# A change to a kernel

A Trainium2 kernel in Tile for eight cores. Each change is traced through the code before it is run; then its result is given, and at the end why.

## The inputs

From the reference program:

~~~python
kernel_name = 'mk_xattn_ffn_d1_seqx_r8_b32f87'
~~~

The reference program's inputs, by name, type and shape, before any split over the cores:

~~~text
x: bfloat16 [16, 128, 256]
ctx_2048: bfloat16 [16, 128, 256]
L0_xattn_time_decay: bfloat16 [256]
L0_xattn_time_first: bfloat16 [256]
L0_ffn_Wg: bfloat16 [16, 256]
L0_ffn_W1: bfloat16 [16, 176, 256]
L0_ffn_W3: bfloat16 [16, 176, 256]
L0_ffn_W2: bfloat16 [16, 256, 176]
L0_ffn_Ws1: bfloat16 [352, 256]
L0_ffn_Ws3: bfloat16 [352, 256]
L0_ffn_Ws2: bfloat16 [256, 352]
~~~

## The kernel

This version passes the check below.

~~~python
import concourse.bass as bass
import concourse.tile as tile
from concourse import mybir
from concourse.masks import make_identity
F32 = mybir.dt.float32
BF16 = mybir.dt.bfloat16
U32 = mybir.dt.uint32
ALU = mybir.AluOpType
ACT = mybir.ActivationFunctionType
AX = mybir.AxisListType
EIGHT = ("core_a", "core_b", "hbm")
GROUPS = [list(range(8))]
CLAMP = 2.0e17
def input_shard_spec():
    return {
        "x": (EIGHT, None, None),
        "ctx_2048": (EIGHT, None, None),
        "L0_ffn_W1": (EIGHT, None, None),
        "L0_ffn_W3": (EIGHT, None, None),
        "L0_ffn_W2": (EIGHT, None, None),
        "L0_ffn_Ws1": (EIGHT, None),
        "L0_ffn_Ws3": (EIGHT, None),
        "L0_ffn_Ws2": (None, EIGHT),
    }
def kernel(tc, ins, outs):
    nc = tc.nc
    with (
        tc.sbuf_pool(name="const", bufs=1) as const,
        tc.sbuf_pool(name="hp", bufs=3) as hp,
        tc.psum_pool(name="ph", bufs=2) as ph,
        tc.psum_pool(name="pm", bufs=2) as pm,
        tc.psum_pool(name="pacc", bufs=2) as pacc,
        tc.manual_schedule(),
    ):
        body(tc, nc, ins, outs[0], const, hp, ph, pm, pacc)
def body(tc, nc, ins, out, const, hp, ph, pm, pacc):
    V, S, G, T = nc.vector, nc.scalar, nc.gpsimd, nc.tensor
    x, ctx = ins["x"], ins["ctx_2048"]
    def sb(shape, dt, name):
        return const.tile(shape, dt, name=name)
    def sb2(shape, dt, name):
        return [const.tile(shape, dt, name=f"{name}{b}") for b in range(2)]
    xt = sb2([128, 256], BF16, "xt")
    ct = sb2([128, 256], BF16, "ct")
    wn = [sb([128, 3, 256], BF16, "w1n"), sb([128, 3, 256], BF16, "w3n")]
    wsn = [sb([44, 256], BF16, "ws1n"), sb([44, 256], BF16, "ws3n")]
    w2n = sb([128, 2, 396], BF16, "w2n")
    ws2 = sb([128, 2, 44], BF16, "ws2")
    tdf = sb([128, 2, 2], BF16, "tdf")
    wgn = sb([16, 256], BF16, "wgn")
    flat = [ins[n].rearrange("e i d -> (e i) d") for n in ("L0_ffn_W1", "L0_ffn_W3")]
    nc.sync.dma_start(out=xt[0][:], in_=x[0])
    for w in range(2):
        nc.scalar.dma_start(out=wn[w][:, 0:2, :], in_=flat[w][0:256].rearrange("(t p) d -> p t d", p=128))
    S.preload_act_table_set("natural_log_exp_and_others")
    with nc.allow_non_contiguous_dma("small vectors"):
        G.dma_start(out=tdf[:, 0, :], in_=ins["L0_xattn_time_decay"].rearrange("(h p) -> p h", p=128))
    nc.sync.dma_start(out=xt[1][:], in_=x[1])
    nc.sync.dma_start(out=ct[0][:], in_=ctx[0])
    for w in range(2):
        nc.sync.dma_start(out=wn[w][0:96, 2, :], in_=flat[w][256:352])
    nc.sync.dma_start(out=wsn[0][:], in_=ins["L0_ffn_Ws1"][:])
    nc.sync.dma_start(out=wsn[1][:], in_=ins["L0_ffn_Ws3"][:])
    nc.sync.dma_start(out=ct[1][:], in_=ctx[1])
    nc.sync.dma_start(out=w2n[:, :, 0:176], in_=ins["L0_ffn_W2"][0].rearrange("(k p) i -> p k i", p=128))
    nc.sync.dma_start(out=w2n[:, :, 192:368], in_=ins["L0_ffn_W2"][1].rearrange("(k p) i -> p k i", p=128))
    with nc.allow_non_contiguous_dma("small vectors"):
        nc.sync.dma_start(out=ws2[:], in_=ins["L0_ffn_Ws2"].rearrange("(k p) i -> p k i", p=128))
    nc.sync.dma_start(out=wgn[:], in_=ins["L0_ffn_Wg"][:])
    wl = [sb([128, 512], BF16, "wl0"), sb([128, 512], BF16, "wl1"), sb([128, 560], BF16, "wl2")]
    w2l = [sb([128, 512], BF16, "w2l0"), sb([128, 256], BF16, "w2l1")]
    d2l = sb([12, 256], BF16, "d2l")
    g13 = [sb([128, 8, 512], BF16, "g13a"), sb([128, 8, 512], BF16, "g13b"), sb([128, 8, 560], BF16, "g13c")]
    g2 = [sb([128, 8, 512], BF16, "g2a"), sb([128, 8, 256], BF16, "g2b")]
    gd = sb([96, 256], BF16, "gd")
    every = [sb([128, 8, 256], BF16, "every0"), sb([128, 8, 128], BF16, "every1"), sb([128, 8, 128], BF16, "every2")]
    pieces = [(g13[0], wl[0]), (g13[1], wl[1]), (g13[2], wl[2]), (g2[0], w2l[0]), (g2[1], w2l[1]), (gd, d2l)]
    epst = sb([128, 1], F32, "epst")
    G.memset(epst[:], 1e-5)
    idf = sb([128, 128], F32, "idf")
    make_identity(nc, idf[:])
    idb = sb([128, 128], BF16, "idb")
    G.tensor_copy(idb[:], idf[:])
    with nc.allow_non_contiguous_dma("small vectors"):
        G.dma_start(out=tdf[:, 1, :], in_=ins["L0_xattn_time_first"].rearrange("(h p) -> p h", p=128))
    with tc.collective(
        replica_groups=GROUPS, shared_outs=[p[0][:] for p in pieces] + [e[:] for e in every], sems=9
    ) as cc:
        rest(tc, nc, out, cc, locals())
def rest(tc, nc, out, cc, env):
    const, hp, ph, pm, pacc = (env[k] for k in ("const", "hp", "ph", "pm", "pacc"))
    V, S, G, T, sb, sb2 = (env[k] for k in ("V", "S", "G", "T", "sb", "sb2"))
    xt, ct, wn, wsn, w2n, ws2, tdf, wgn = (env[k] for k in ("xt", "ct", "wn", "wsn", "w2n", "ws2", "tdf", "wgn"))
    wl, w2l, d2l, g13, g2, gd, every, pieces = (env[k] for k in ("wl", "w2l", "d2l", "g13", "g2", "gd", "every", "pieces"))
    epst, idf, idb = (env[k] for k in ("epst", "idf", "idb"))
    neghalf = sb([128, 1], F32, "neghalf")
    G.memset(neghalf[:], -0.5)
    g8 = sb([128, 2, 8], F32, "g8")
    dl = sb2([128, 2, 128], F32, "dl")
    E = sb2([128, 2, 128], BF16, "E")
    A = sb2([128, 2, 128], F32, "A")
    B = sb2([128, 2, 128], F32, "B")
    for b in range(2):
        G.memset(dl[b][:, :, 0:1], 0.0)
        G.memset(E[b][:, :, 0:1], 1.0)
        G.memset(A[b][:, :, 0:1], 0.0)
        G.memset(B[b][:, :, 0:1], 0.0)
    G.memset(g8[:], -3.0e38)
    iota4 = sb([128, 16, 4], F32, "iota4")
    G.iota(iota4[:], pattern=[[1, 16], [0, 4]], base=0, channel_multiplier=0, allow_small_or_imprecise_dtypes=True)
    st = sb2([128, 6], F32, "st")
    mv = sb2([128, 2], F32, "mv")
    rs = sb2([128, 1], F32, "rs")
    kt = sb2([128, 256], F32, "kt")
    v = sb2([128, 2, 128], BF16, "v")
    wv = sb([128, 2], F32, "wv")
    nwv = sb([128, 2], F32, "nwv")
    uv = sb([128, 2], F32, "uv")
    kp = [None, None]
    vp = [None, None]
    wlv = [t[:, 0:512].rearrange("p (k w c) -> p k w c", k=2, w=2) for t in wl]
    wld = wl[2][:, 512:560].rearrange("p (k w c) -> p k w c", k=2, w=2)
    for b in range(2):
        V.bn_stats(st[b][:], xt[b][:])
        V.bn_aggr(mv[b][:], st[b][:])
        S.activation(rs[b][:], mv[b][:, 1:2], ACT.Ln, bias=epst[:])
        S.activation(rs[b][:], rs[b][:], ACT.Exp, scale=-0.5)
        V.tensor_scalar(kt[b][:], xt[b][:], mv[b][:, 0:1], rs[b][:], ALU.subtract, ALU.mult)
        if b == 0:
            S.activation(nwv[:], tdf[:, 0, :], ACT.Exp)
    V.tensor_scalar(wv[:], nwv[:], -1.0, None, ALU.mult)
    V.tensor_copy(uv[:], tdf[:, 1, :])
    def centre(b):
        kp[b] = pacc.tile([128, 2, 128], F32, name="kp", tag="acc")
        for h in range(2):
            T.transpose(kp[b][:, h, :], kt[b][:, h * 128 : (h + 1) * 128], idf[:])
    def vtrans(b):
        vp[b] = pm.tile([128, 2, 128], BF16, name="vp", tag="m")
        for h in range(2):
            T.transpose(vp[b][:, h, :], ct[b][:, h * 128 : (h + 1) * 128], idb[:])
    pwa = ph.tile([128, 2, 2, 256], BF16, name="pwa", tag="h1")
    pwb = ph.tile([128, 2, 2, 140], BF16, name="pwb", tag="h3")
    for t in range(2):
        for w in range(2):
            for k in range(2):
                T.transpose(pwa[:, k, w, t * 128 : (t + 1) * 128], wn[w][:, t, k * 128 : (k + 1) * 128], idb[:])
        if t == 0:
            centre(0)
    S.copy(wlv[0], pwa[:, :, :, 0:128])
    vtrans(0)
    centre(1)
    for w in range(2):
        for k in range(2):
            T.transpose(pwb[:, k, w, 0:96], wn[w][0:96, 2, k * 128 : (k + 1) * 128], idb[0:96, 0:96])
            T.transpose(pwb[:, k, w, 96:140], wsn[w][:, k * 128 : (k + 1) * 128], idb[0:44, 0:44])
    vtrans(1)
    wgt = sb([128, 2, 16], F32, "wgt")
    S.copy(v[0][:], vp[0][:])
    S.copy(wlv[1][:, :, :, 0:48], pwa[:, :, :, 128:176])
    S.copy(wlv[1][:, :, :, 64:128], pwa[:, :, :, 176:240])
    S.copy(wlv[1][:, :, :, 48:64], pwb[:, :, :, 96:112])
    sent = [0]
    def send(n):
        for _ in range(n):
            i = sent[0]
            sent[0] += 1
            dst, src = pieces[i]
            pat = "R p f -> S p R f" if i < 5 else "R p f -> S (R p) f"
            inc = cc.remote_dma_broadcast_einops(dst[:], src[:], remote_sem=cc.sems[i], repeat=pat)
            cc.wait_inc(cc.sems[i], inc, acquire=[dst[:]])
    send(1)
    P = sb2([128, 2, 128], F32, "P")
    X1 = sb2([128, 2, 128], BF16, "X1")
    X2 = sb2([128, 2, 128], BF16, "X2")
    e2v = sb2([128, 2, 128], BF16, "e2v")
    Ev = sb2([128, 2, 128], F32, "Ev")
    D = sb2([128, 2, 128], F32, "D")
    y = sb2([128, 2, 128], F32, "y")
    yp = [None, None]
    x1 = sb2([128, 256], F32, "x1")
    xn = sb2([128, 256], F32, "xn")
    xnt = sb2([128, 2, 128], BF16, "xnt")
    xnf = sb2([128, 2, 128], F32, "xnf")
    def wkv_max(b):
        for h in range(2):
            V.tensor_tensor_scan(P[b][:, h, :], wv[:, h : h + 1].to_broadcast([128, 128]), kp[b][:, h, :], -1.0e38, ALU.add, ALU.max)
        for h in range(2):
            V.tensor_tensor(dl[b][:, h, 1:], kp[b][:, h, 1:], P[b][:, h, :-1], ALU.subtract)
    def wkv_exp(b, which):
        for i in which:
            for h in range(2):
                if i == 0:
                    S.activation(X2[b][:, h, :], dl[b][:, h, :], ACT.Exp, bias=nwv[:, h : h + 1])
                elif i == 1:
                    S.activation(X1[b][:, h, :], dl[b][:, h, :], ACT.Exp, bias=wv[:, h : h + 1], scale=-1.0)
                else:
                    S.activation(E[b][:, h, 1:], dl[b][:, h, 1:], ACT.Exp, bias=uv[:, h : h + 1])
    def wkv_min(b):
        V.tensor_scalar(X2[b][:], X2[b][:], 1.0, None, ALU.min)
        V.tensor_tensor(e2v[b][:], X2[b][:], v[b][:], ALU.mult)
        V.tensor_scalar(X1[b][:], X1[b][:], 1.0, None, ALU.min)
    def wkv_scan(b, dst, add, halves=(0, 1)):
        for h in halves:
            V.tensor_tensor_scan(dst[b][:, h, 1:], X1[b][:, h, 0:127], add[b][:, h, 0:127], 0.0, ALU.mult, ALU.add)
    def wkv_den(b):
        V.tensor_scalar(E[b][:, :, 1:], E[b][:, :, 1:], CLAMP, None, ALU.min)
        V.tensor_tensor(D[b][:], B[b][:], E[b][:], ALU.add)
        G.tensor_tensor(Ev[b][:], E[b][:], v[b][:], ALU.mult)
        S.activation(D[b][:], D[b][:], ACT.Ln)
        S.activation(D[b][:], D[b][:], ACT.Exp, scale=-1.0)
    def wkv_y(b):
        for h in range(2):
            V.tensor_tensor(A[b][:, h], A[b][:, h], Ev[b][:, h], ALU.add)
        yp[b] = pm.tile([128, 256], F32, name="yp", tag="m")
        T.matmul(yp[b][:], idb[:], xt[b][:], start=True, stop=False)
        for h in range(2):
            V.tensor_tensor(y[b][:, h], A[b][:, h], D[b][:, h], ALU.mult)
            T.matmul(yp[b][:, h * 128 : (h + 1) * 128], y[b][:, h, :], idf[:], is_transpose=True, start=False, stop=(h == 1))
    st2 = sb2([128, 2, 6], F32, "st2")
    def ln2_stats(b):
        for h in range(2):
            V.bn_stats(st2[b][:, h], yp[b][:, h * 128 : (h + 1) * 128])
        V.bn_aggr(mv[b][:], st2[b][:])
        if b == 0:
            S.activation(rs[b][:], mv[b][:, 1:2], ACT.Ln, bias=epst[:])
            S.activation(rs[b][:], rs[b][:], ACT.Exp, scale=-0.5)
        else:
            G.tensor_scalar(rs[b][:], mv[b][:, 1:2], 1e-5, None, ALU.add)
            G.tensor_tensor(rs[b][:], rs[b][:], neghalf[:], ALU.pow)
    xp = [None, None]
    def ln2(b):
        xp[b] = pm.tile([128, 2, 128], F32, name="xp", tag="m")
        for h in range(2):
            c = slice(h * 128, (h + 1) * 128)
            V.tensor_scalar(xn[b][:, c], yp[b][:, c], mv[b][:, 0:1], rs[b][:], ALU.subtract, ALU.mult)
            T.transpose(xp[b][:, h, :], xn[b][:, c], idf[:])
    def ln2_out(b):
        V.tensor_copy(xnt[b][:, 0], xp[b][:, 0])
        if b == 0:
            V.tensor_copy(xnt[b][:, 1], xp[b][:, 1])
        else:
            S.copy(xnt[b][:, 1], xp[b][:, 1])
        S.copy(xnf[b][:], xp[b][:])
    def keep(b):
        S.copy(x1[b][:], yp[b][:])
    def fill(n):
        for _ in range(n):
            T.matmul(warm[:], idb[:], wl[0][:, 0:256], start=True, stop=True)
    G.tensor_copy(
        w2n[:, :, 0:384].rearrange("p k (g c) -> p k g c", c=192)[:, :, :, 176:192],
        ws2[:, :, 0:32].rearrange("p k (g c) -> p k g c", c=16),
    )
    G.tensor_copy(w2n[:, :, 384:396], ws2[:, :, 32:44])
    pw2 = ph.tile([128, 4, 256], BF16, name="pw2", tag="h1")
    for t in range(4):
        n = 128 if t < 3 else 12
        for k in range(2):
            T.transpose(pw2[0:n, t, k * 128 : (k + 1) * 128], w2n[:, k, t * 128 : t * 128 + n], idb[:])
    pg = ph.tile([128, 2, 16], BF16, name="pg", tag="h3")
    for k in range(2):
        T.transpose(pg[:, k, :], wgn[:, k * 128 : (k + 1) * 128], idb[0:16, 0:16])
    warm = pacc.tile([128, 256], F32, name="warm", tag="acc")
    wkv_max(0)
    wkv_exp(0, (0, 1, 2))
    wkv_max(1)
    send(1)
    fill(12)
    wkv_exp(1, (0, 1))
    wkv_min(0)
    wkv_scan(0, B, X2)
    wkv_den(0)
    wkv_scan(0, A, e2v)
    S.copy(v[1][:], vp[1][:])
    wkv_exp(1, (2,))
    wkv_y(0)
    fill(14)
    S.copy(wlv[2][:, :, :, 0:16], pwa[:, :, :, 240:256])
    S.copy(wlv[2][:, :, :, 16:112], pwb[:, :, :, 0:96])
    S.copy(wlv[2][:, :, :, 112:128], pwb[:, :, :, 112:128])
    S.copy(wld, pwb[:, :, :, 128:140])
    S.copy(w2l[0][:], pw2[:, 0:2, :].rearrange("p t c -> p (t c)"))
    wkv_min(1)
    wkv_scan(1, B, X2, (0,))
    ln2_stats(0)
    S.copy(w2l[1][:], pw2[:, 2, :])
    S.copy(d2l[:], pw2[0:12, 3, :])
    S.copy(wgt[:], pg[:])
    send(1)
    wkv_scan(1, B, X2, (1,))
    wkv_den(1)
    send(3)
    S.preload_act_table_set("silu_and_others")
    ln2(0)
    wkv_scan(1, A, e2v)
    ln2_out(0)
    CB = sb([128, 2, 16, 128], BF16, "CB")
    cdram = nc.dram_tensor("cdram", [32, 128], BF16)
    cT = sb([32, 128], BF16, "cT")
    def gate_logits():
        lp = pm.tile([128, 2, 16], F32, name="lp", tag="m")
        for b in range(2):
            for k in range(2):
                T.matmul(lp[:, b, :], xnf[b][:, k, :], wgt[:, k, :], start=(k == 0), stop=(k == 1))
        return lp
    def gate(lp):
        B16 = [128, 2, 16]
        mx = sb([128, 2], F32, "mx")
        V.tensor_reduce(mx[:], lp[:], AX.X, ALU.max)
        yield
        ls = sb(B16, F32, "ls")
        V.tensor_tensor(ls[:], lp[:], mx[:].unsqueeze(2).to_broadcast(B16), ALU.subtract)
        th = sb(B16, F32, "th")
        S.activation(th[:], ls[:], ACT.Tanh, scale=0.5)
        yield
        V.tensor_reduce(g8[:, :, 0:4], ls[:].rearrange("p b (g c) -> p b g c", c=4), AX.X, ALU.max)
        m8 = sb([128, 2, 8], F32, "m8")
        i8 = sb([128, 2, 8], U32, "i8")
        den = sb(B16, F32, "den")
        V.tensor_scalar(den[:], th[:], -1.0, 1.0, ALU.mult, ALU.add)
        yield
        for b in range(2):
            V.max(m8[:, b], g8[:, b])
        V.reciprocal(den[:], den[:])
        yield
        for b in range(2):
            V.max_index(i8[:, b], m8[:, b], g8[:, b])
        ex = sb(B16, F32, "ex")
        V.scalar_tensor_tensor(ex[:], th[:], 1.0, den[:], ALU.add, ALU.mult)
        yield
        fi = sb([128, 2, 8], F32, "fi")
        V.tensor_copy(fi[:], i8[:])
        sm = sb([128, 2], F32, "sm")
        V.tensor_reduce(sm[:], ex[:], AX.X, ALU.add)
        yield
        oh = sb([128, 2, 4, 2], F32, "oh")
        V.tensor_tensor(
            oh[:], iota4[:, 0:4, 0:2].unsqueeze(1).to_broadcast([128, 2, 4, 2]),
            fi[:, :, 0:2].unsqueeze(2).to_broadcast([128, 2, 4, 2]), ALU.is_equal)
        V.reciprocal(sm[:], sm[:])
        yield
        gm = sb([128, 2, 4], F32, "gm")
        V.tensor_reduce(gm[:], oh[:], AX.X, ALU.add)
        V.tensor_tensor(ex[:], ex[:], sm[:].unsqueeze(2).to_broadcast(B16), ALU.mult)
        yield
        V.tensor_scalar(gm[:], gm[:], 1.0, 1.0e30, ALU.subtract, ALU.mult)
        yield
        ml = sb(B16, F32, "ml")
        V.tensor_tensor(
            ml[:].rearrange("p b (g c) -> p b g c", c=4), ls[:].rearrange("p b (g c) -> p b g c", c=4),
            gm[:].unsqueeze(3).to_broadcast([128, 2, 4, 4]), ALU.add)
        yield
        m8b = sb([128, 2, 8], F32, "m8b")
        i8b = sb([128, 2, 8], U32, "i8b")
        for b in range(2):
            V.max(m8b[:, b], ml[:, b])
        yield
        for b in range(2):
            V.max_index(i8b[:, b], m8b[:, b], ml[:, b])
        yield
        fib = sb([128, 2, 8], F32, "fib")
        V.tensor_copy(fib[:], i8b[:])
        yield
        ohb = sb([128, 2, 16, 4], F32, "ohb")
        for b in range(2):
            V.tensor_tensor(ohb[:, b], iota4[:], fib[:, b, 0:4].unsqueeze(1).to_broadcast([128, 16, 4]), ALU.is_equal)
        yield
        sel = sb(B16, F32, "sel")
        V.tensor_reduce(sel[:], ohb[:], AX.X, ALU.add)
        yield
        V.tensor_tensor(cb[:], ex[:], sel[:], ALU.mult)
        yield
    cb = sb([128, 2, 16], BF16, "cb")
    def spread():
        cp = pm.tile([32, 128], BF16, name="cp", tag="m")
        T.transpose(cp[:], cb[:].rearrange("p b e -> p (b e)"), idb[:])
        S.copy(cT[:], cp[:])
        nc.sync.dma_start(out=cdram[:], in_=cT[:])
        for b in range(2):
            nc.sync.dma_start(
                out=CB[:, b].rearrange("p e t -> p (e t)"),
                in_=cdram[b * 16 : (b + 1) * 16].rearrange("e t -> (e t)").partition_broadcast(128),
            )
    gd13 = sb([128, 2, 2, 96], BF16, "gd13")
    H = sb2([128, 25, 128], BF16, "H")
    groups = [(j, q) for j in range(3) for q in range(2)] + [(3, 0)]
    pp = {}
    def mm1(b, gi):
        j, q = groups[gi]
        n, rows = (4, 128) if j < 3 else (1, 96)
        p1 = ph.tile([128, 4, 128], F32, name="p1", tag="h1")
        p3 = ph.tile([128, 4, 128], F32, name="p3", tag="h3")
        pp[b, gi] = p1, p3
        for w in range(2):
            for i in range(n):
                for k in range(2):
                    if j < 3:
                        lhs = g13[j][:, q * 4 + i, (k * 2 + w) * 128 : (k * 2 + w + 1) * 128]
                    else:
                        lhs = gd13[:, k, w, :]
                    T.matmul(pp[b, gi][w][0:rows, i, :], lhs, xnt[b][:, k, :], start=(k == 0), stop=(k == 1))
    def ew1(b, gi, via_act=False):
        j, q = groups[gi]
        n, rows = (4, 128) if j < 3 else (1, 96)
        p1, p3 = (p[0:rows, 0:n, :] for p in pp.pop((b, gi)))
        s = hp.tile([128, 4, 128], BF16, name="s")[0:rows, 0:n, :]
        S.activation(s, p1, ACT.Silu)
        if via_act:
            t = hp.tile([128, 4, 128], BF16, name="h3s")[0:rows, 0:n, :]
            S.copy(t, p3)
            p3 = t
        V.tensor_tensor(H[b][0:rows, gi * 4 : gi * 4 + n, :], s, p3, ALU.mult)
    def scale(b, gi, eng):
        j, q = groups[gi]
        rsl = slice(q * 4, q * 4 + 4)
        cv = CB[:, b].rearrange("p (r e) t -> p r e t", e=2)
        hh = H[b][:, gi * 4 : gi * 4 + 4, :] if j < 3 else None
        parts = {0: [(0, 128, 0)], 1: [(0, 48, 0), (64, 128, 1)], 2: [(0, 112, 1)], 3: []}[j]
        for lo, hi, e in parts:
            eng.tensor_tensor(hh[lo:hi], hh[lo:hi], cv[lo:hi, rsl, e, :], ALU.mult)
    acc = [None, None]
    def stage2(b, gi, d0=0, d1=256):
        j, q = groups[gi]
        n, rows = (4, 128) if j < 3 else (1, 96)
        if acc[b] is None:
            acc[b] = pacc.tile([128, 256], F32, name="acc", tag="acc")
        for i in range(n):
            r = q * 4 + i
            rhs = gd[:, d0:d1] if j == 3 else (
                g2[0][:, r, j * 256 + d0 : j * 256 + d1] if j < 2 else g2[1][:, r, d0:d1])
            T.matmul(acc[b][:, d0:d1], H[b][0:rows, gi * 4 + i, :], rhs, start=(gi == 0 and i == 0), stop=(j == 3))
    osb = sb2([128, 256], BF16, "osb")
    ov = out.rearrange("(r b) t d -> b t r d", b=2)
    def finish(i, b, d0, d1):
        V.tensor_tensor(osb[b][:, d0:d1], acc[b][:, d0:d1], x1[b][:, d0:d1], ALU.add)
        inc = cc.remote_dma_broadcast_einops(every[i][:], osb[b][:, d0:d1], remote_sem=cc.sems[6 + i], repeat="R p f -> S p R f")
        cc.wait_inc(cc.sems[6 + i], inc, acquire=[every[i][:]])
        nc.sync.dma_start(out=ov[b][:, :, d0:d1], in_=every[i][:])
    mm1(0, 0)
    wkv_y(1)
    mm1(0, 1)
    ln2_stats(1)
    ew1(0, 0)
    keep(0)
    mm1(0, 2)
    ew1(0, 1)
    ln2(1)
    ln2_out(1)
    mm1(0, 3)
    ew1(0, 2)
    lp = gate_logits()
    steps = gate(lp)
    G.tensor_copy(
        gd13[:].rearrange("p k w (r c) -> p (k w) r c", c=12),
        g13[2][:, :, 512:560].rearrange("p r (a c) -> p a r c", c=12),
    )
    next(steps)
    next(steps)
    todo = [(0, 4), (0, 5), (0, 6)] + [(1, gi) for gi in range(7)]
    prev = (0, 3)
    for i, (b, gi) in enumerate(todo):
        mm1(b, gi)
        ew1(*prev, via_act=i < 4)
        prev = (b, gi)
        for _ in range(4):
            next(steps, None)
        if i == 0:
            keep(1)
        if i == 5:
            spread()
    ew1(*prev)
    for gi in range(6):
        scale(0, gi, V)
    for gi in range(6):
        scale(1, gi, G if gi in (3, 5) else V)
    for gi in range(7):
        stage2(0, gi)
    finish(0, 0, 0, 256)
    for i, (d0, d1) in enumerate(((0, 128), (128, 256))):
        for gi in range(7):
            stage2(1, gi, d0, d1)
        finish(1 + i, 1, d0, d1)
~~~

## The check

Each version is built for the chip and then run in the instruction-level simulator with its race detector on. The run must end, and the outputs must be finite and agree with the reference within bounds. A version can fail by a data race, a semaphore race, a deadlock, NaN or inf, wrong values, a read of memory that it has not written, or a refusal by the build. The simulator fills memory that was never written with NaN and refuses most reads of bytes that still belong to an earlier tile. Tile gives a tile its slot at its first write; tiles of one tag take their slots in the order in which the code first writes them, while other ready work may be reordered; a deadlock over slots is found when the kernel is built.

## Change 1, to the kernel above

~~~diff
--- before.py
+++ after.py
@@ -294,92 +294,80 @@
     wkv_scan(1, A, e2v)
     ln2_out(0)
     CB = sb([128, 2, 16, 128], BF16, "CB")
-    cdram = nc.dram_tensor("cdram", [32, 128], BF16)
-    cT = sb([32, 128], BF16, "cT")
-    def gate_logits():
-        lp = pm.tile([128, 2, 16], F32, name="lp", tag="m")
-        for b in range(2):
-            for k in range(2):
-                T.matmul(lp[:, b, :], xnf[b][:, k, :], wgt[:, k, :], start=(k == 0), stop=(k == 1))
+    cdram = nc.dram_tensor("cdram", [2, 16, 128], BF16)
+    cT = sb2([16, 128], BF16, "cT")
+    cb = sb2([128, 16], BF16, "cb")
+    def logits(b):
+        lp = pacc.tile([128, 16], F32, name="lp", tag="acc")
+        for k in range(2):
+            T.matmul(lp[:], xnf[b][:, k, :], wgt[:, k, :], start=(k == 0), stop=(k == 1))
         return lp
-    def gate(lp):
-        B16 = [128, 2, 16]
-        mx = sb([128, 2], F32, "mx")
+    def gate(b, lp):
+        t = lambda shape, dt, name: const.tile(shape, dt, name=f"{name}{b}")
+        g4 = lambda ap: ap.rearrange("p (g c) -> p g c", c=4)
+        mx = t([128, 1], F32, "mx")
         V.tensor_reduce(mx[:], lp[:], AX.X, ALU.max)
         yield
-        ls = sb(B16, F32, "ls")
-        V.tensor_tensor(ls[:], lp[:], mx[:].unsqueeze(2).to_broadcast(B16), ALU.subtract)
-        th = sb(B16, F32, "th")
+        ls = t([128, 16], F32, "ls")
+        V.tensor_scalar(ls[:], lp[:], mx[:], None, ALU.subtract)
+        th = t([128, 16], F32, "th")
         S.activation(th[:], ls[:], ACT.Tanh, scale=0.5)
         yield
-        V.tensor_reduce(g8[:, :, 0:4], ls[:].rearrange("p b (g c) -> p b g c", c=4), AX.X, ALU.max)
-        m8 = sb([128, 2, 8], F32, "m8")
-        i8 = sb([128, 2, 8], U32, "i8")
-        den = sb(B16, F32, "den")
+        V.tensor_reduce(g8[:, b, 0:4], g4(ls[:]), AX.X, ALU.max)
+        yield
+        m8 = t([128, 8], F32, "m8")
+        V.max(m8[:], g8[:, b])
+        den = t([128, 16], F32, "den")
         V.tensor_scalar(den[:], th[:], -1.0, 1.0, ALU.mult, ALU.add)
         yield
-        for b in range(2):
-            V.max(m8[:, b], g8[:, b])
+        i8 = t([128, 8], U32, "i8")
+        V.max_index(i8[:], m8[:], g8[:, b])
         V.reciprocal(den[:], den[:])
         yield
-        for b in range(2):
-            V.max_index(i8[:, b], m8[:, b], g8[:, b])
-        ex = sb(B16, F32, "ex")
-        V.scalar_tensor_tensor(ex[:], th[:], 1.0, den[:], ALU.add, ALU.mult)
-        yield
-        fi = sb([128, 2, 8], F32, "fi")
+        fi = t([128, 8], F32, "fi")
         V.tensor_copy(fi[:], i8[:])
-        sm = sb([128, 2], F32, "sm")
-        V.tensor_reduce(sm[:], ex[:], AX.X, ALU.add)
-        yield
-        oh = sb([128, 2, 4, 2], F32, "oh")
-        V.tensor_tensor(
-            oh[:], iota4[:, 0:4, 0:2].unsqueeze(1).to_broadcast([128, 2, 4, 2]),
-            fi[:, :, 0:2].unsqueeze(2).to_broadcast([128, 2, 4, 2]), ALU.is_equal)
+        ex = t([128, 16], F32, "ex")
+        sm = t([128, 1], F32, "sm")
+        V.scalar_tensor_tensor(ex[:], th[:], 1.0, den[:], ALU.add, ALU.mult, accum_out=sm[:])
+        yield
+        oh = t([128, 4, 2], F32, "oh")
+        V.tensor_tensor(oh[:], iota4[:, 0:4, 0:2], fi[:, 0:2].unsqueeze(1).to_broadcast([128, 4, 2]), ALU.is_equal)
         V.reciprocal(sm[:], sm[:])
         yield
-        gm = sb([128, 2, 4], F32, "gm")
+        gm = t([128, 4], F32, "gm")
         V.tensor_reduce(gm[:], oh[:], AX.X, ALU.add)
-        V.tensor_tensor(ex[:], ex[:], sm[:].unsqueeze(2).to_broadcast(B16), ALU.mult)
         yield
         V.tensor_scalar(gm[:], gm[:], 1.0, 1.0e30, ALU.subtract, ALU.mult)
         yield
-        ml = sb(B16, F32, "ml")
-        V.tensor_tensor(
-            ml[:].rearrange("p b (g c) -> p b g c", c=4), ls[:].rearrange("p b (g c) -> p b g c", c=4),
-            gm[:].unsqueeze(3).to_broadcast([128, 2, 4, 4]), ALU.add)
-        yield
-        m8b = sb([128, 2, 8], F32, "m8b")
-        i8b = sb([128, 2, 8], U32, "i8b")
-        for b in range(2):
-            V.max(m8b[:, b], ml[:, b])
-        yield
-        for b in range(2):
-            V.max_index(i8b[:, b], m8b[:, b], ml[:, b])
-        yield
-        fib = sb([128, 2, 8], F32, "fib")
+        ml = t([128, 16], F32, "ml")
+        V.tensor_tensor(g4(ml[:]), g4(ls[:]), gm[:].unsqueeze(2).to_broadcast([128, 4, 4]), ALU.add)
+        yield
+        m8b = t([128, 8], F32, "m8b")
+        V.max(m8b[:], ml[:])
+        yield
+        i8b = t([128, 8], U32, "i8b")
+        V.max_index(i8b[:], m8b[:], ml[:])
+        yield
+        fib = t([128, 8], F32, "fib")
         V.tensor_copy(fib[:], i8b[:])
         yield
-        ohb = sb([128, 2, 16, 4], F32, "ohb")
-        for b in range(2):
-            V.tensor_tensor(ohb[:, b], iota4[:], fib[:, b, 0:4].unsqueeze(1).to_broadcast([128, 16, 4]), ALU.is_equal)
-        yield
-        sel = sb(B16, F32, "sel")
+        ohb = t([128, 16, 4], F32, "ohb")
+        V.tensor_tensor(ohb[:], iota4[:], fib[:, 0:4].unsqueeze(1).to_broadcast([128, 16, 4]), ALU.is_equal)
+        yield
+        sel = t([128, 16], F32, "sel")
         V.tensor_reduce(sel[:], ohb[:], AX.X, ALU.add)
         yield
-        V.tensor_tensor(cb[:], ex[:], sel[:], ALU.mult)
-        yield
-    cb = sb([128, 2, 16], BF16, "cb")
-    def spread():
-        cp = pm.tile([32, 128], BF16, name="cp", tag="m")
-        T.transpose(cp[:], cb[:].rearrange("p b e -> p (b e)"), idb[:])
-        S.copy(cT[:], cp[:])
-        nc.sync.dma_start(out=cdram[:], in_=cT[:])
-        for b in range(2):
-            nc.sync.dma_start(
-                out=CB[:, b].rearrange("p e t -> p (e t)"),
-                in_=cdram[b * 16 : (b + 1) * 16].rearrange("e t -> (e t)").partition_broadcast(128),
-            )
+        V.scalar_tensor_tensor(cb[b][:], ex[:], sm[:], sel[:], ALU.mult, ALU.mult)
+        yield
+    def spread(b):
+        cp = pm.tile([16, 128], BF16, name="cp", tag="m")
+        T.transpose(cp[:], cb[b][:], idb[:])
+        S.copy(cT[b][:], cp[:])
+        nc.sync.dma_start(out=cdram[b], in_=cT[b][:])
+        nc.sync.dma_start(
+            out=CB[:, b].rearrange("p e t -> p (e t)"),
+            in_=cdram[b].rearrange("e t -> (e t)").partition_broadcast(128),
+        )
     gd13 = sb([128, 2, 2, 96], BF16, "gd13")
     H = sb2([128, 25, 128], BF16, "H")
     groups = [(j, q) for j in range(3) for q in range(2)] + [(3, 0)]
@@ -398,7 +386,8 @@
                     else:
                         lhs = gd13[:, k, w, :]
                     T.matmul(pp[b, gi][w][0:rows, i, :], lhs, xnt[b][:, k, :], start=(k == 0), stop=(k == 1))
-    def ew1(b, gi, via_act=False):
+    ss = {}
+    def sil(b, gi, via_act=False):
         j, q = groups[gi]
         n, rows = (4, 128) if j < 3 else (1, 96)
         p1, p3 = (p[0:rows, 0:n, :] for p in pp.pop((b, gi)))
@@ -408,7 +397,11 @@
             t = hp.tile([128, 4, 128], BF16, name="h3s")[0:rows, 0:n, :]
             S.copy(t, p3)
             p3 = t
-        V.tensor_tensor(H[b][0:rows, gi * 4 : gi * 4 + n, :], s, p3, ALU.mult)
+        ss[b, gi] = s, p3
+    def h3(b, gi):
+        j, q = groups[gi]
+        n, rows = (4, 128) if j < 3 else (1, 96)
+        V.tensor_tensor(H[b][0:rows, gi * 4 : gi * 4 + n, :], *ss.pop((b, gi)), ALU.mult)
     def scale(b, gi, eng):
         j, q = groups[gi]
         rsl = slice(q * 4, q * 4 + 4)
@@ -436,45 +429,90 @@
         cc.wait_inc(cc.sems[6 + i], inc, acquire=[every[i][:]])
         nc.sync.dma_start(out=ov[b][:, :, d0:d1], in_=every[i][:])
     mm1(0, 0)
+    sil(0, 0)
     wkv_y(1)
+    g0 = gate(0, logits(0))
     mm1(0, 1)
     ln2_stats(1)
-    ew1(0, 0)
+    step = lambda g, n: [next(g, None) for _ in range(n)]
+    step(g0, 2)
+    h3(0, 0)
+    sil(0, 1)
+    mm1(0, 2)
     keep(0)
-    mm1(0, 2)
-    ew1(0, 1)
+    step(g0, 2)
+    sil(0, 2)
     ln2(1)
+    h3(0, 1)
     ln2_out(1)
     mm1(0, 3)
-    ew1(0, 2)
-    lp = gate_logits()
-    steps = gate(lp)
+    step(g0, 2)
+    h3(0, 2)
+    step(g0, 2)
+    g1 = gate(1, logits(1))
+    sil(0, 3, True)
+    mm1(0, 4)
+    step(g0, 2)
+    h3(0, 3)
+    step(g0, 3)
+    keep(1)
     G.tensor_copy(
         gd13[:].rearrange("p k w (r c) -> p (k w) r c", c=12),
         g13[2][:, :, 512:560].rearrange("p r (a c) -> p a r c", c=12),
     )
-    next(steps)
-    next(steps)
-    todo = [(0, 4), (0, 5), (0, 6)] + [(1, gi) for gi in range(7)]
-    prev = (0, 3)
-    for i, (b, gi) in enumerate(todo):
-        mm1(b, gi)
-        ew1(*prev, via_act=i < 4)
-        prev = (b, gi)
-        for _ in range(4):
-            next(steps, None)
-        if i == 0:
-            keep(1)
-        if i == 5:
-            spread()
-    ew1(*prev)
-    for gi in range(6):
-        scale(0, gi, V)
-    for gi in range(6):
-        scale(1, gi, G if gi in (3, 5) else V)
-    for gi in range(7):
+    sil(0, 4, True)
+    mm1(0, 5)
+    step(g0, 4)
+    h3(0, 4)
+    step(g1, 1)
+    sil(0, 5, True)
+    mm1(0, 6)
+    spread(0)
+    h3(0, 5)
+    step(g1, 3)
+    sil(0, 6)
+    mm1(1, 0)
+    h3(0, 6)
+    step(g1, 3)
+    sil(1, 0, True)
+    mm1(1, 1)
+    h3(1, 0)
+    step(g1, 4)
+    sil(1, 1, True)
+    mm1(1, 2)
+    h3(1, 1)
+    step(g1, 3)
+    sil(1, 2)
+    mm1(1, 3)
+    step(g1, 4)
+    h3(1, 2)
+    scale(0, 0, G)
+    scale(0, 2, G)
+    sil(1, 3, True)
+    mm1(1, 4)
+    spread(1)
+    h3(1, 3)
+    scale(0, 1, V)
+    scale(0, 3, V)
+    sil(1, 4)
+    stage2(0, 0)
+    stage2(0, 1)
+    mm1(1, 5)
+    h3(1, 4)
+    scale(0, 4, V)
+    scale(0, 5, V)
+    sil(1, 5)
+    stage2(0, 2)
+    stage2(0, 3)
+    mm1(1, 6)
+    h3(1, 5)
+    sil(1, 6)
+    h3(1, 6)
+    for gi in range(4, 7):
         stage2(0, gi)
     finish(0, 0, 0, 256)
+    for gi in range(6):
+        scale(1, gi, G if gi == 5 else V)
     for i, (d0, d1) in enumerate(((0, 128), (128, 256))):
         for gi in range(7):
             stage2(1, gi, d0, d1)
~~~

### Trace

1. Hunks in order.
 - `cdram` becomes [2,16,128]; `cT` and `cb` become per-batch tiles.
 - `logits(b)` replaces `gate_logits`: a [128,16] F32 tile, moved from pm tag "m" to pacc tag "acc".
 - `gate(b, lp)` is per batch. Its sum comes from `accum_out=sm[:]`, and normalization folds into the last `scalar_tensor_tensor`.
 - `spread(b)` uses a [16,128] BF16 `cp` on tag "m" and writes `cdram[b]` and `CB[:, b]`.
 - `ew1` splits into `sil` (ScalarE) and `h3` (VectorE), joined by `ss`.
 - The tail is reordered by hand: `g0`/`g1` steps are interleaved, stage 2 of batch 0 starts early, and the batch-1 scales follow `finish(0, 0, 0, 256)`.

2. Generator counts. Segments by yield: mx; ls/th; g8; m8/den; i8/recip; fi/ex/sm; oh/recip sm; gm; gm scale; ml; m8b; i8b; fib; ohb; sel; cb. That is 16.
 `g0` steps are 2+2+2+2+2+3 = 13, then `step(g0, 4)` runs segments 14, 15, 16 and exhausts it before `spread(0)`.
 `g1` steps are 1+3+3+4+3 = 14, then `step(g1, 4)` runs 15 and 16 before `spread(1)`. Both `cb` tiles are written before their transpose.

3. Tag "acc", two slots. First writes in order: kp0, kp1, warm, lp0, lp1, acc0, acc1.
 - kp0 and kp1 end at `wkv_max`; warm ends at `fill(14)`. All precede `logits(0)`.
 - lp0 is last read in segment 2 (`V.tensor_scalar(ls[:], lp[:], ...)`), run by the first `step(g0, 2)`, before `logits(1)`.
 - lp1's segment 2 runs in the first `step(g1, 3)`, well before `stage2(0, 0)` creates acc0.
 - acc1 first appears after `finish(0, 0, 0, 256)`, with acc0 the only other holder. No wait points forward.

4. Tag "m", two slots: vp0, vp1, yp0, xp0, yp1, xp1, cp0, cp1. The delicate one is yp1, written in `wkv_y(1)` while yp0 still awaits `keep(0)`.
 Could yp1 wait for yp0's slot? `keep(0)` now follows the Tanh of segment 2 on ScalarE. That Tanh waits on VectorE work behind `ln2_stats(1)`, which reads yp1, so such a wait would be a cycle.
 However, xp0's last readers are `ln2_out(0)`: `V.tensor_copy(xnt[b][:, 0]...)` and its companions, including `S.copy(xnf[b][:], xp[b][:])`. All precede `wkv_y(1)`. With slots taken from a free pool, xp0's slot serves yp1.
 xp1 in `ln2(1)` comes after `keep(0)`. cp0 comes after `ln2_out(1)` and `keep(1)`. cp1 finds the other slot free.

5. Tags "h1"/"h3", two slots each. Before each `mm1`, it is enough that the tile two groups back has been consumed.
 - mm1(0,2): `sil(0, 0)` and `h3(0, 0)` are done. mm1(0,3): `h3(0, 1)` is done. mm1(0,4): `h3(0, 2)`.
 - mm1(0,5): `sil(0, 3, True)` copies p3 out, so both banks are free. mm1(0,6): `sil(0, 4, True)`. mm1(1,0): `sil(0, 5, True)`.
 - mm1(1,1): `h3(0, 6)`. mm1(1,2) and mm1(1,3): via-ACT copies of (1,0) and (1,1). mm1(1,4): `h3(1, 2)`.
 - mm1(1,5): `sil(1, 3, True)`. mm1(1,6): `h3(1, 4)`.
 Every release precedes its demand. Banks are ph 4 + pm 2 + pacc 2 = 8, as the hardware has.

6. hp, three slots per tag. The most overlap is `sil(0, 2)` before `h3(0, 1)`: two live `s` tiles. The h3s tiles overlap no further. Each `ss.pop` follows its `sil`, and all 14 groups get both calls.

7. Data for batch 1. `logits(1)` needs `xnf[1]`, from `ln2_out(1)` before it; `wgt` was copied much earlier. mm1(1,*) reads `xnt[1]`, also from `ln2_out(1)`. `gd13` is copied by G before `mm1(0, 6)`.

8. Gate arithmetic. ex = (1+th)/(1-th) = exp(ls), with den in [1,2]. Old: ex·(1/sum), then ×sel. New: `V.scalar_tensor_tensor(cb[b][:], ex[:], sm[:], sel[:], ALU.mult, ALU.mult)`, the same product.
 Does `accum_out` sum, or apply op1 (mult)? The Trainium skill does not say for this instruction; it speaks of an accumulator output as a second instruction of the op. The printed lines show only a F32 [128,1] destination, and the accumulated tensor is F32 too, so low precision is not involved. A product would give wrong values; this stays a residual risk.
 Shapes: `oh` [128,4,2] against fi[:,0:2] broadcast; `ml` [128,4,4] against gm broadcast; `ohb` [128,16,4] against fib[:,0:4]. All match. `g8[:, b, 4:8]` keeps -3.0e38 from the memset.

9. Spread. `T.transpose(cp[:], cb[b][:], idb[:])` maps [128,16] to [16,128] BF16, matching the input dtype. The DMA into `cdram[b]` and the broadcast read back address the same 2048 elements, laid out (e,t) as `CB[:, b]` flattens. The DRAM write-then-read pair is two DMAs on one queue, which the Trainium skill says does not order them; Tile's dependency tracking on the named tensor must supply the wait, and both accesses name `cdram[b]`, so the overlap is visible.

10. Scales and stage 2, batch 0. scale(0,0) and scale(0,2) on G come after `spread(0)`, `h3(0, 0)` and `h3(0, 2)`; G touches only SBUF. scale(0,1) and scale(0,3) precede `stage2(0, 0)`; 4 and 5 precede `stage2(0, 2)`. Group 6 needs none. Each stage 2 thus reads scaled H.
 acc0 has start only at gi 0, i 0; the interleaved mm1 groups and cp sit in other banks, so their start flags, which clear bits per bank, leave the open sum alone.

11. Batch 1. All `h3(1, gi)` and `spread(1)` precede the scale loop, which precedes `stage2(1, ...)`. `finish(0, ...)` uses sem 6, `finish(1+i)` sems 7 and 8, unchanged. Its broadcast precedes its wait on every core, and nothing a peer must send for sem 6 lies after that wait. acc1's second start comes after the first half has closed, with the second half's group only then opened.

12. Forecast. No forward wait, missing producer or bank overlap shows. The riskiest new access is yp1's slot, closed by `ln2_out(0)` having read xp0 out beforehand; next is the meaning of `accum_out`. The version should pass.

Verdict before the run: it passes the check (chance of passing: 82 in 100).

### Result

The version passed the check.

## Why change 1 passed

A near version deadlocked:

~~~text
concourse.bass_interp.DeadlockException: Deadlock detected!
Tile lp_441 (needed by I-442, InstMatmult from kernel.py::303) is waiting for a slot of tag 'm' of pool 'pm' (bufs=2); all of that tag's slots are held by yp_341, yp_435.
If the tiles on a line above must be live at the same time, raise bufs= for their tag or give some of them another tag.
Core 0, ins I-443, InstMatmult from kernel.py::303 deadlocked waiting for instruction I-442, InstMatmult from kernel.py::303 to start in instruction I-443
Core 0, ins I-446, InstMatmult from kernel.py::388 deadlocked waiting for instruction I-443, InstMatmult from kernel.py::303 to start in instruction I-446
[cut]
~~~

From that version to this one:

~~~diff
--- before.py
+++ after.py
@@ -299,5 +299,5 @@
     cb = sb2([128, 16], BF16, "cb")
     def logits(b):
-        lp = pm.tile([128, 16], F32, name="lp", tag="m")
+        lp = pacc.tile([128, 16], F32, name="lp", tag="acc")
         for k in range(2):
             T.matmul(lp[:], xnf[b][:, k, :], wgt[:, k, :], start=(k == 0), stop=(k == 1))
~~~

The easiest place to break is `g0 = gate(0, logits(0))`, now issued right after `wkv_y(1)` and before `keep(0)`. The line that keeps it right is `lp = pacc.tile([128, 16], F32, name="lp", tag="acc")`. Earlier "acc" tiles are finished by then: `kp` was last read in `wkv_max`, and `warm` was last written in `fill(14)`. Both are issued before, so lp0 finds a free slot.

The near version differs only in taking `lp` from `pm`, tag "m". Its message says `lp_441` waits while `yp_341, yp_435` hold both slots; by code order these are likely yp0 and yp1. yp0's last reader is `keep(0)`, on ScalarE behind the gate's Tanh and behind `sil(0, 1)`. The Tanh needs `ls`, computed from `lp`. `sil(0, 1)` needs `mm1(0, 1)`, queued on TensorE after the logits; the blocked I-446 is likely one of its matmuls. yp1 stays held until `ln2(1)` and `keep(1)`, later still. So neither slot can be freed before `lp` is written.

The rule, from the message, is that a tile waits until a slot of its own tag is free. The kernel before the change also kept `lp` on "m", but `gate_logits()` came after `keep(0)` and `ln2_out(1)`, when xp1's slot could be reused.

The trace in hindsight. Step 3 decided it: it lists the "acc" order and shows `kp` and `warm` finished before `logits(0)`. Recounted: 16 gate segments, 13 and 14 steps before the closing calls, 8 PSUM banks, 14 `sil`/`h3` pairs.

Step 4 found the cycle through `keep(0)` and the Tanh, but asked it of yp1; the near run shows it caught lp0 when `lp` sat on "m". Step 12 ranked yp1's slot riskiest, while the moved `logits` call needed the guard most.

Step 8 left open what `accum_out` accumulates; the pass agrees with a sum in the simulator. Step 9's wait between the two `cdram[b]` DMAs rested on Tile's tracking; the race detector reported nothing. A chip run: not run.

To carry over. When a PSUM tile's first write moves ahead of the last read of older tiles, list who holds its tag's slots there, and check that at least one slot is free or has no releasing read queued behind work that needs the new tile.
